# A change to a kernel

A Trainium2 kernel in raw Bass. Each change is traced through the code before it is run; then its result is given, and at the end why.

## The inputs

From the reference program:

~~~python
kernel_name = 'mk_xattn_ffn_d4_seqx_r8_c27f85'
~~~

The reference program's inputs, by name, type and shape:

~~~text
x: float32 [4, 512, 128]
ctx_768: float32 [4, 77, 96]
mask_BxS2_bf1: bool [4, 77]
L0_xattn_Wq: float32 [128, 1024]
L0_xattn_Wk: float32 [96, 1024]
L0_xattn_Wv: float32 [96, 1024]
L0_xattn_Wo: float32 [1024, 128]
L0_xattn_bo: float32 [128]
L0_ffn_gate_w: float32 [8, 128]
L0_ffn_w1: float32 [8, 128, 128]
L0_ffn_w2: float32 [8, 128, 128]
L0_ffn_w3: float32 [8, 128, 128]
L0_ffn_sw1: float32 [128, 128]
L0_ffn_sw2: float32 [128, 128]
L0_ffn_sw3: float32 [128, 128]
L0_ffn_expert_bias: float32 [8]
L1_xattn_Wq: float32 [128, 1024]
L1_xattn_Wk: float32 [96, 1024]
L1_xattn_Wv: float32 [96, 1024]
L1_xattn_Wo: float32 [1024, 128]
L1_xattn_bo: float32 [128]
L1_ffn_Wr: float32 [128, 8]
L1_ffn_norm_w: float32 [8, 128]
L1_ffn_Wg: float32 [8, 128, 256]
L1_ffn_Wu: float32 [8, 128, 256]
L1_ffn_Wd: float32 [8, 256, 128]
L1_ffn_f_norm: float32 [128]
L1_ffn_fWg: float32 [128, 64]
L1_ffn_fWu: float32 [128, 64]
L1_ffn_fWd: float32 [64, 128]
L2_xattn_g_norm: float32 [128]
L2_xattn_null_kv: float32 [2, 64]
L2_xattn_Wq: float32 [128, 1024]
L2_xattn_Wkv: float32 [96, 2048]
L2_xattn_Wout: float32 [1024, 128]
L2_xattn_g_out: float32 [128]
L2_ffn_gate_w: float32 [8, 128]
L2_ffn_lb_bias: float32 [8]
L2_ffn_expert_gate_w: float32 [8, 64, 128]
L2_ffn_expert_up_w: float32 [8, 64, 128]
L2_ffn_expert_down_w: float32 [8, 128, 64]
L2_ffn_shared_gate_w: float32 [128, 128]
L2_ffn_shared_up_w: float32 [128, 128]
L2_ffn_shared_down_w: float32 [128, 128]
L3_xattn_wq: float32 [128, 128]
L3_xattn_bq: float32 [128]
L3_xattn_wk: float32 [128, 96]
L3_xattn_bk: float32 [128]
L3_xattn_wv: float32 [128, 96]
L3_xattn_bv: float32 [128]
L3_xattn_wo: float32 [128, 128]
L3_xattn_bo: float32 [128]
L3_ffn_ln_gamma: float32 [128]
L3_ffn_ln_beta: float32 [128]
L3_ffn_router_w: float32 [8, 128]
L3_ffn_w12: float32 [8, 1024, 128]
L3_ffn_w3: float32 [8, 128, 512]
~~~

## The kernel

This version passes the check below. Parts that the changes do not touch are left out, as marked.

~~~python
from contextlib import ExitStack
import numpy as np
import concourse.bass as bass
from concourse import mybir
F32 = mybir.dt.float32
BF16 = mybir.dt.bfloat16
U8 = mybir.dt.uint8
I32 = mybir.dt.int32
ALU = mybir.AluOpType
ACT = mybir.ActivationFunctionType
AX = mybir.AxisListType
P = 128
B, S, D, CD, NK = 4, 512, 128, 96, 77
T = B * S // P
TPB = S // P
E = 8
NTOK = B * S
LN_EPS = 1e-5
RMS_EPS = 1e-6
# ... lines 20 to 24 left out
PER = [2, 1, 2, 16]
CHUNKS = [8, 8, 8, 1]
HALVES = [2, 1, 2, 2]
LAG = [2, 3, 2, 2]
GROUP = [2, 4, 2, 2]
PEEL = [2, 1, 2, 2]
# ... lines 31 to 36 stand in the diff
F0["end"] = F0["down"] + EB * 128
F1 = dict(gate=0, norm=8, g=17, u=17 + 128, down=17 + 2 * 128)
F1["end"] = F1["down"] + 128
F2 = dict(gate=0, bias=8, g=136, u=136 + 5 * 128, down=136 + 10 * 128)
F2["end"] = F2["down"] + 5 * 128
F3 = dict(gate=0, gamma=8, beta=9, end=10)
FA_COLS = max(F0["end"], F2["end"])
C_ID, C_ONE, C_TRI, C_IOTA, C_BM, C_GO = 0, 128, 256, 384, 512, 528
# ... lines 45 to 55 stand in the diff
STEPS = {l: HID[l] * len(GROUPS[l]) for l in (1, 3)}
# ... lines 57 to 68 stand in the diff
            return ctx.enter_context(nc.sbuf_tensor(name, shape, dt))
        def sem(name):
            return ctx.enter_context(nc.semaphore(name))
        X = sb("X", [P, T, D])
        XTA = sb("XTA", [P, NTOK])
        AW = sb("AW", [P, 4096])
        G = sb("G", [P, B * 16 * KMAX])
        VW = sb("VW", [P, B, 10, D])
        KV = sb("KV", [P, 8, B * NK + 1])
        VB = sb("VB", [P, 8, 2 * PADV + 2 * KMAX])
        FA = sb("FA", [P, FA_COLS])
        FB = sb("FB", [P, F1["end"]])
        FC = sb("FC", [P, F3["end"]])
# ... lines 82 to 85 left out
        RW = sb("RW", [P, 2, T, ROW])
# ... lines 87 to 90 left out
        CN = sb("CN", [P, C_END])
# ... lines 92 to 98 left out
        NH = sb("NH", [P, T])
        ST = sb("ST", [P, T, 6])
        SM = sb("SM", [P, 16, T])
# ... lines 102 to 114 left out
        GS = sb("GS", [P, 2, 512])
        HS = sb("HS", [P, 2, 512])
        RT = sb("RT", [P, 12, T, E])
        RC = sb("RC", [P, 2, 24, E])
        W9 = sb("W9", [P, T, EB])
        S9 = sb("S9", [P, T, EB])
        W2 = sb("W2", [P, 4, E])
        PS = ctx.enter_context(nc.psum_tensor("PS", [P, 8, 512], F32))
        ident = CN[:, C_ID:C_ID + P]
        ones = CN[:, C_ONE:C_ONE + P]
        before = CN[:, C_TRI:C_TRI + P]
        iota = CN[:, C_IOTA:C_IOTA + T * E].rearrange("p (t e) -> p t e", e=E)
        headmask = CN[:, C_BM:C_BM + 16]
# ... lines 128 to 130 left out
        gamma, beta = (FC[:, F3[n]:F3[n] + 1] for n in ("gamma", "beta"))
        x_in, const_in, stored = sem("x_in"), sem("const_in"), sem("stored")
# ... lines 133 to 139 stand in the diff
        xn_ready, xt_ready, xtb_ready = sem("xn_ready"), sem("xt_ready"), sem("xtb_ready")
        q_ready, qtb_ready = sem("q_ready"), sem("qtb_ready")
        score_ready, max_ready, sub_ready, exp_ready = sem("score_ready"), sem("max_ready"), sem("sub_ready"), sem("exp_ready")
        sum_ready, inv_ready, prob_ready = sem("sum_ready"), sem("inv_ready"), sem("prob_ready")
        pt_ready, pte_ready, out_ready, upd_done = sem("pt_ready"), sem("pte_ready"), sem("out_ready"), sem("upd_done")
        o_chain, o_eps, o_rstd = sem("o_chain"), sem("o_eps"), sem("o_rstd")
        zero_made, slots_clear, r_idx, scattered = sem("zero_made"), sem("slots_clear"), sem("r_idx"), sem("scattered")
        ws_in, xs_in, y_out = ([sem(f"{n}{k}") for k in range(2)] for n in ("ws_in", "xs_in", "y_out"))
        xs_blank, ids_set, ids_ready, rows_copied = sem("xs_blank"), sem("ids_set"), sem("ids_ready"), sem("rows_copied")
        xs_turned, xts_ready, y_made, ys_ready = sem("xs_turned"), sem("xts_ready"), sem("y_made"), sem("ys_ready")
        y_back = [sem(f"y_back{b}") for b in range(B)]
        x_acc = sem("x_acc")
        f_xn, f_xt, f_xta, f_gate = sem("f_xn"), sem("f_xt"), sem("f_xta"), sem("f_gate")
        r_chain, r_logit, r_exp, r_count, r_sums, r_done, wn_done = (
            sem("r_chain"), sem("r_logit"), sem("r_exp"), sem("r_count"), sem("r_sums"), sem("r_done"), sem("wn_done"))
        e_up, e_act, e_mul, e_down, e_acc = sem("e_up"), sem("e_act"), sem("e_mul"), sem("e_down"), sem("e_acc")
        t_in, t_up, t_act, t_mul, t_tr, t_ev, t_out, t_upd = (sem(n) for n in (
            "t_in", "t_up", "t_act", "t_mul", "t_tr", "t_ev", "t_out", "t_upd"))
        xres_done, bms_made = sem("xres_done"), sem("bms_made")
        block = ctx.enter_context(nc.Block())
        VB3 = VB[:, :, :].rearrange("p j n -> p (j n)")
# ... lines 161 to 164 left out
        def wait(eng, s, v):
            if isinstance(v, int) and v <= 0:
                return
            eng.wait_ge(s, v)
# ... lines 169 to 203 left out
        def at(start, n):
            return slice(start, start + n) if isinstance(start, int) else bass.ds(start, n)
# ... lines 206 to 220 left out
        def values_made(l):
            return PREP0[l] + sum(prep_counts(l)[:3])
        PREP0 = [sum(sum(prep_counts(m)) for m in range(l)) for l in range(5)]
        @block.sync
        def _(sp):
# ... lines 226 to 248 left out
            def sparse_experts(l):
                G = len(GROUPS[l])
# ... lines 251 to 292 left out
        def _(pe):
            mm = nc.tensor.matmul
            def prep(l, between):
                k, g, v, vw = prep_counts(l)
                n0 = PREP0[l]
# ... lines 298 to 309 left out
                if l < 3:
                    dh = P // PER[l]
                    for h in range(g):
# ... lines 313 to 319 left out
                        mm(PS[:, bk_, 0:n], AW[r:r + dh, 2048 + j * P:2048 + (j + 1) * P], KV[r:r + dh, j, 0:n],
                           start=True, stop=True).then_inc(p_mm, 1)
                between()
                for j in range(v):
                    bk_ = bank()
                    mm(PS[:, bk_, 0:B * NK], AW[0:CD, wide + j * P:wide + (j + 1) * P], CT[:, :], start=True, stop=True).then_inc(p_mm, 1)
            def project_values(l):
# ... lines 327 to 332 left out
                def bank():
                    pe.wait_ge(p_ev, slot[0] - 1)
                    slot[0] += 1
# ... lines 336 to 343 stand in the diff
                                m = rows_of(l, c)
                                r = 8 * KEYS[l] * hf + P * c
                                ws = windows(l, r, m) if l < 3 else [(0, r)]
                                for n, (j, col) in enumerate(ws):
                                    lhs = VB[:, j, col:col + m] if l < 3 else VB3[:, col:col + m]
                                    op = mm(PS[0:m, bk_, (c % 4) * P:(c % 4 + 1) * P], lhs,
                                            AW[:, w0 + j * P:w0 + (j + 1) * P], start=(n == 0), stop=(n == len(ws) - 1))
                            op.then_inc(p_mm, 1)
# ... lines 352 to 450 left out
            def front(l):
                pe.wait_ge(fw_in[l], 16)
                fbuf = {1: FB, 3: FC}.get(l, FA)
# ... lines 454 to 479 left out
            def experts0():
                pe.wait_ge(p_ev, values_made(1))
                pe.wait_ge(r_done, 1)
                def up(t, par, g):
                    n = t * 3 + g
                    if g == 0:
                        pe.wait_ge(t_in, t + 1)
                    wait(pe, t_mul, n - 1)
                    q = (par * 3 + g) % 2
                    mm(PS[:, 2 * q, 0:384], XTB[:, par, :], FA[:, F0["up"] + g * 768:F0["up"] + g * 768 + 384], start=True, stop=True)
                    mm(PS[:, 2 * q + 1, 0:384], XTB[:, par, :], FA[:, F0["up"] + g * 768 + 384:F0["up"] + g * 768 + 768],
                       start=True, stop=True).then_inc(t_up, 1)
# ... lines 492 to 499 left out
                def down(t, par, g):
                    n = t * 3 + g
                    if g == 0:
                            wait_from(pe, stats_done, 2 * T, t - 1)
                    pe.wait_ge(t_ev, n + 1)
                    for k in range(3):
                        e = g * 3 + k
                        op = mm(PS[:, 6 + par, 0:D], PT[:, k, :], FA[:, F0["down"] + e * P:F0["down"] + (e + 1) * P],
                                start=(e == 0), stop=(e == EB - 1))
                    if g == 2:
                        op.then_inc(t_out, 1)
                def before_by_two(t, par, g):
                    return (t, par, 0) if g == 2 else (t - 1, 1 - par, g + 1)
                def body(t, par):
                    for g in range(3):
# ... lines 515 to 517 left out
                        up(t, par, g)
                        if late:
                            down(*before_by_two(t, par, g))
                in_pairs(pe, body)
# ... lines 522 to 536 stand in the diff
                    if n >= 2:
# ... lines 538 to 555 stand in the diff
                    for n in range(N):
                        up(b, n)
                        if n:
                            down(b, n - 1)
                    down(b, N - 1)
                    pe.wait_ge(e_mul, n0 + (b + 1) * N)
                    pe.wait_ge(e_acc, q0 + (b + 1) * Q)
            def sparse_experts(l):
                G, N, H = len(GROUPS[l]), STEPS[l], HID[l]
                steps, r = steps_of(l), ROUND[l]
                n0, g0 = SLOT0[l], GROUP0[l]
                pe.wait_ge(r_done, l + 1)
                if l == 1:
                    pe.wait_ge(p_ev, values_made(2))
                def turn(e, k):
                    pe.wait_ge(xs_in[k], 16 * (E // 2 * r + (e - k) // 2 + 1) if isinstance(e, int) else 8 * (e - k) + 16 * (E // 2 * r + 1))
                    wait(pe, xts_ready, E * r + e)
# ... lines 573 to 577 left out
                def up(e, k, n):
                    g, tiles, before, c = steps[n]
                    q = (k * N + n) % 2
                    if n == 0:
                        pe.wait_ge(xts_ready, E * r + e + 1)
                        pe.wait_ge(ws_in[k], 16 * (E // 2 * r + (e - k) // 2 + 1) if isinstance(e, int) else 8 * (e - k) + 16 * (E // 2 * r + 1))
                    wait(pe, e_mul, n0 + e * N + n - 1)
                    rhs = XTS[:, k, before * P:(before + tiles) * P]
                    mm(PS[:, q, 0:tiles * P], WS[:, k, c * P:(c + 1) * P], rhs, start=True, stop=True)
                    mm(PS[:, 2 + q, 0:tiles * P], WS[:, k, (H + c) * P:(H + c + 1) * P], rhs, start=True, stop=True).then_inc(e_up, 1)
                def down(e, k, n):
                    g, tiles, before, c = steps[n]
                    q = (k * N + n) % 2
                    pe.wait_ge(e_mul, n0 + e * N + n + 1)
                    if c == 0:
                        wait(pe, ys_ready, g0 + e * G + g - 1)
                    for j in range(tiles):
                        op = mm(PS[:, 4 + (k * G + g) % 2, j * P:(j + 1) * P], HS[:, q, j * P:(j + 1) * P],
                                WS[:, k, (2 * H + c) * P:(2 * H + c + 1) * P],
                                start=(c == 0 and j == 0), stop=(c == H - 1), skip_group_check=True)
                    if c == H - 1:
                        op.then_inc(y_made, 1)
# ... lines 600 to 615 left out
            for l in range(4):
# ... lines 617 to 619 left out
                    prep(l + 1, lambda: router(l))
                else:
# ... lines 622 to 629 stand in the diff
                    project_values(l + 1)
        @block.scalar
        def _(act):
            A = nc.scalar.activation
            def prep(l):
                k, g, v, vw = prep_counts(l)
                slot = [PREP0[l]]
                def bank():
                    slot[0] += 1
                    act.wait_ge(p_mm, slot[0])
                    return 6 + (slot[0] - 1) % 2
                bkv = [bk, bv] if l == 3 else [0.0, 0.0]
                def take(dst, src, bias):
                    if l == 3:
# ... lines 644 to 650 stand in the diff
                for h in range(g):
                    b_ = bank()
                    o = 1 if l == 2 else 0
                    dst = gview(l)[:, :, h, o:o + NK]
                    src = PS[:, b_, 0:B * NK].rearrange("p (b k) -> p b k", k=NK)
# ... lines 656 to 659 left out
                    else:
                        A(dst, src, ACT.Copy, scale=float(SCALE[l])).then_inc(p_ev, 1)
                for j in range(v):
                    b_ = bank()
                    take(KV[:, 1 if l == 3 else j, 0:B * NK], PS[:, b_, 0:B * NK], bkv[1]).then_inc(p_ev, 1)
            def project_values(l):
                slot = [values_made(l)]
                def bank():
                    slot[0] += 1
                    act.wait_ge(p_mm, slot[0])
# ... lines 670 to 677 left out
            def attention(l):
                H = HALVES[l]
# ... lines 680 to 744 left out
            def experts0():
                def gate(t, par, g):
# ... lines 747 to 749 left out
                    wait(act, t_mul, n - 1)
# ... lines 751 to 754 left out
                def ev(t, par, g):
                    n = t * 3 + g
                    act.wait_ge(t_tr, n + 1)
                    A(PT[:, 0:3, :], PS[:, 4, 0:384].rearrange("p (c n) -> p c n", n=P), ACT.Copy).then_inc(t_ev, 1)
                act.wait_ge(r_done, 1)
# ... lines 760 to 762 left out
                            ev(*((t, par, 0) if g == 2 else (t - 1, 1 - par, g + 1)))
                        gate(t, par, g)
# ... lines 765 to 779 stand in the diff
                steps, r = steps_of(l), ROUND[l]
                n0, g0 = SLOT0[l], GROUP0[l]
                def turned(e, k):
                    act.wait_ge(xs_turned, E * r + e + 1)
                    wait(act, e_up, n0 + (e - 1) * N)
# ... lines 785 to 793 left out
                def gate(e, k, n):
                    tiles, q = steps[n][1], (k * N + n) % 2
                    act.wait_ge(e_up, n0 + e * N + n + 1)
                    wait(act, e_mul, n0 + e * N + n - 1)
                    A(GS[:, q, 0:tiles * P], PS[:, q, 0:tiles * P], ACT.Gelu if l == 1 else ACT.Silu).then_inc(e_act, 1)
# ... lines 799 to 821 left out
            A(gcol[:, 0:1], g_norm, ACT.Copy, scale=float(SCALE[2])).then_inc(zeroed, 1)
# ... lines 823 to 825 left out
            for l in range(4):
                attention(l)
                front(l)
                router(l)
                if l < 3:
# ... lines 831 to 838 stand in the diff
                    project_values(l + 1)
# ... lines 840 to 857 stand in the diff
                        r = 64 * hh
                        c = PADV + hh * KEYS[2]
                        g.tensor_copy(VB[r:r + 64, :, c:c + 1], CN[r:r + 64, C_COL + 2:C_COL + 3].unsqueeze(1).to_broadcast([64, 8, 1])).then_inc(null_in, 1)
                        pool.wait_ge(null_in, 2 + hh)
                if l == 1:
                    pool.wait_ge(fw_in[1], 16)
                    for o in (F1["g"], F1["u"]):
                        w = FB[:, o:o + P]
                        g.tensor_scalar(w, w, FB[:, F1["norm"] + E:F1["norm"] + EB], None, ALU.mult).then_inc(wn_done, 1)
                if l == 3:
                    g.tensor_scalar(BMS[:, :], headmask, float(SCALE[3]), None, ALU.mult).then_inc(bms_made, 1)
                    pool.wait_ge(bms_made, 1)
                    pool.wait_ge(p_ev, PREP0[3] + 1)
                    for b in range(B):
                        g.tensor_tensor(gview(3)[:, b, :, :], KV[:, 0, b * NK:(b + 1) * NK].unsqueeze(1).to_broadcast([P, 16, NK]),
                                        BMS[:, :].unsqueeze(2).to_broadcast([P, 16, NK]), ALU.mult).then_inc(gk_done, 1)
            def value_blocks(l):
                pool.wait_ge(p_ev, values_made(l))
# ... lines 876 to 900 stand in the diff
                u0 = UNIT0[l]
                def normalise(t, ph, hf):
# ... lines 903 to 906 left out
                    g.tensor_tensor(p, p, RI[:, q, :].unsqueeze(2).to_broadcast([P, 8, KEYS[l]]), ALU.mult).then_inc(prob_ready, 1)
                def o_pow(t, par):
                    pool.wait_ge(o_eps, t + 1)
                    g.tensor_tensor(OR[:, par, :], OE[:, par, :], NH[:, 0:1], ALU.pow).then_inc(o_rstd, 1)
# ... lines 911 to 951 left out
            g.memset(NH[:, :], -0.5).then_inc(nh_made, 1)
# ... lines 953 to 955 left out
            g.tensor_scalar(XS[:, 0, :, D], CN[:, C_SPARE:C_SPARE + SLOT_TILES[3]], float(2 * NTOK), None, ALU.add).then_inc(zero_made, 1)
            g.tensor_copy(RW[:, :, :, D], spare).then_inc(ids_set, 1)
            pool.wait_ge(ids_set, 1)
# ... lines 959 to 967 stand in the diff
                    experts0()
                if l in (1, 3):
# ... lines 970 to 974 left out
        def _(dve):
            v = nc.vector
            links = [0]
            def link(op):
                links[0] += 1
                op.then_inc(r_chain, 1)
                dve.wait_ge(r_chain, links[0])
            def tt(o, a, b_, op):
                return v.tensor_tensor(o, a, b_, op)
            def ts(o, a, s1, s2, op0, op1=None):
                return v.tensor_scalar(o, a, s1, s2, op0, op1) if op1 is not None else v.tensor_scalar(o, a, s1, s2, op0)
            def deviations(stage):
                l = stage // 2
                dve.wait_ge(stats_done, T * (stage + 1))
                m0, m1, q0, q1 = (ST[:, :, i] for i in (1, 4, 2, 5))
                link(tt(SM[:, 1, :], m0, m1, ALU.add))
                link(tt(SM[:, 2, :], q0, q1, ALU.add))
                link(tt(SM[:, 3, :], m0, m1, ALU.subtract))
                link(tt(SM[:, 3, :], SM[:, 3, :], SM[:, 3, :], ALU.mult))
# ... lines 994 to 1011 stand in the diff
                H = HALVES[l]
                t0, u0 = T * l, UNIT0[l]
                K8 = 8 * KEYS[l]
                def x_norm(t, par):
                    wait_from(dve, xt_ready, t0, t - 1)
                    v.tensor_scalar(XN[:, par, :], X[:, t, :], SM[:, 0, at(t, 1)], SM[:, 10, at(t, 1)],
# ... lines 1018 to 1020 left out
                def largest(t, ph, hf):
                    u, q = t * H + hf, (ph * H + hf) % 2
                    dve.wait_ge(score_ready, u0 + u + 1)
                    v.tensor_reduce(MX[:, q, :], scored(q), AX.X, ALU.max).then_inc(max_ready, 1)
                def shift(t, ph, hf):
                    u, q = t * H + hf, (ph * H + hf) % 2
                    dve.wait_ge(max_ready, u0 + u + 1)
                    wait(dve, pt_ready, u0 + u - 3)
# ... lines 1029 to 1085 left out
                    begin_update(t, t % 2)
                    end_update(t, t % 2)
# ... lines 1088 to 1095 stand in the diff
            def top2(src):
                for k, (val, oh) in enumerate(((13, 1), (14, 2))):
                    link(v.tensor_reduce(SM[:, val, :], src, AX.X, ALU.max))
                    link(tt(RT[:, 3, :, :], src, wide(SM[:, val, :]), ALU.is_equal))
                    link(v.scalar_tensor_tensor(out=RT[:, 3, :, :], in0=RT[:, 3, :, :], scalar=-16.0, in1=iota, op0=ALU.mult, op1=ALU.add))
                    link(v.tensor_reduce(SM[:, 15, :], RT[:, 3, :, :], AX.X, ALU.min))
# ... lines 1102 to 1105 left out
            def places():
                v.tensor_tensor(RT[:, 5, :, :], RT[:, 1, :, :], RT[:, 2, :, :], ALU.add).then_inc(r_count, 1)
# ... lines 1108 to 1132 left out
            def router(l):
# ... lines 1134 to 1136 left out
                if l == 0:
                    dve.wait_ge(r_exp, 1)
                    link(ts(RT[:, 0, :, :], RT[:, 0, :, :], 1.0, None, ALU.add))
                    link(v.memset(S9[:, :, E:EB], 1.0))
                    link(v.memset(W9[:, :, E:EB], 1.0))
                    link(v.reciprocal(S9[:, :, 0:E], RT[:, 0, :, :]))
                    link(tt(RT[:, 6, :, :], S9[:, :, 0:E], FA[:, F0["bias"]:F0["bias"] + T * E].rearrange("p (t e) -> p t e", e=E), ALU.add))
                    top2(RT[:, 6, :, :])
                    link(tt(RT[:, 1, :, :], RT[:, 1, :, :], RT[:, 2, :, :], ALU.add))
# ... lines 1146 to 1151 stand in the diff
                    dve.wait_ge(r_exp, 2)
                    link(v.tensor_reduce(SM[:, 1, :], RT[:, 0, :, :], AX.X, ALU.add))
                    link(v.reciprocal(SM[:, 2, :], SM[:, 1, :]))
                    link(tt(RT[:, 6, :, :], RT[:, 0, :, :], wide(SM[:, 2, :]), ALU.mult))
# ... lines 1156 to 1167 left out
                    v.tensor_copy(SM[:, 3, :], SM[:, 1, :]).then_inc(r_done, 1)
                if l == 2:
                    v.tensor_tensor(RT[:, 0, :, :], z, FA[:, F2["bias"]:F2["bias"] + T * E].rearrange("p (t e) -> p t e", e=E), ALU.add).then_inc(r_logit, 1)
# ... lines 1171 to 1189 left out
                    v.tensor_tensor(W9[:, :, 0:E], RT[:, 6, :, :], W2[:, 3, :].unsqueeze(1).to_broadcast([P, T, E]), ALU.mult).then_inc(r_done, 1)
                if l == 3:
# ... lines 1192 to 1197 left out
                    link(tt(SM[:, 3, :], SM[:, 12, :], SM[:, 2, :], ALU.mult))
                    places()
                    slot_rows(3)
                    link(tt(RK[:, 3, 0, :], SM[:, 2, :], RK[:, 0, 0, :], ALU.mult))
# ... lines 1202 to 1209 stand in the diff
                dve.wait_ge(r_done, 1)
                def gated(t, par, g):
# ... lines 1212 to 1214 left out
                    wait(dve, t_tr, n - 1)
# ... lines 1216 to 1220 left out
                def update(t, par):
                    dve.wait_ge(t_out, t + 1)
                    v.tensor_tensor(X[:, t, :], X[:, t, :], PS[:, 6 + par, 0:D], ALU.add).then_inc(t_upd, 1)
                    dve.wait_ge(t_upd, t + 1)
                    stats(t)
                def body(t, par):
                    for g in range(3):
                        if g == 2 and not (isinstance(t, int) and t == 0):
                            update(t - 1, 1 - par)
# ... lines 1230 to 1262 stand in the diff
                def numbers(e, k):
                    dve.wait_ge(xs_in[k], 16 * (E // 2 * r + (e - k) // 2 + 1) if isinstance(e, int) else 8 * (e - k) + 16 * (E // 2 * r + 1))
                    wait(dve, y_out[k], outputs_written(l, k, e - 2))
                    n = SLOT_TILES[l]
                    v.tensor_copy(ID[:, k, 0:n], XS[:, k, 0:n, D]).then_inc(ids_ready, 1)
                def pair(e0):
                    for k in range(2):
                        for n in range(N):
                            cols, q = steps[n][1] * P, (k * N + n) % 2
                            dve.wait_ge(e_act, n0 + (e0 + k) * N + n + 1)
                            v.tensor_tensor(HS[:, q, 0:cols], PS[:, 2 + q, 0:cols], GS[:, q, 0:cols], ALU.mult).then_inc(e_mul, 1)
# ... lines 1274 to 1277 left out
                for b in range(B):
                    dve.wait_ge(y_back[b], 16 * 2 * (r + 1))
                    for k in range(2):
# ... lines 1281 to 1283 left out
                        dve.wait_ge(x_acc, a0 + (2 * b + k + 1) * TPB)
# ... lines 1285 to 1296 left out
            for l in range(4):
# ... lines 1298 to 1301 left out
                router(l)
                if l == 1:
# ... lines 1304 to 1311 stand in the diff
    import concourse.bacc as bacc
    from concourse.bass_utils import run_bass_kernel_spmd
# ... lines 1314 to 1334 left out
    up = np.stack([w1.reshape(P, 3, 384), w3.reshape(P, 3, 384)], 2).reshape(P, -1)
# ... lines 1336 to 1355 left out
        np.eye(P, dtype=f), np.ones((P, P), f), (i[:, None] < i[None, :]).astype(f),
        np.broadcast_to(np.tile(np.arange(E, dtype=f), T), (P, P)),
# ... lines 1358 to 1382 left out
~~~

## The check

Each version is built for the chip and then run in the instruction-level simulator with its race detector on. The run must end, and the outputs must be finite and agree with the reference within bounds. A version can fail by a data race, a semaphore race, a deadlock, NaN or inf, wrong values, a read of memory that it has not written, or a refusal by the build. The simulator fills memory that was never written with NaN and refuses most reads of bytes that still belong to an earlier tile.

## Change 1, to the kernel above

~~~diff
--- before.py
+++ after.py
@@ -31,6 +31,7 @@
 SCALE = [64 ** -0.5, 128 ** -0.5, 64 ** -0.5, 8 ** -0.5]
 KMAX = NK + 1
 UNIT0 = [T * sum(HALVES[:l]) for l in range(4)]
+BLOCKS0 = [B * sum(HALVES[:l]) for l in range(4)]
 PADV = 128
 EB = E + 1
 F0 = dict(gate=0, bias=8, up=136, down=136 + EB * 256)
@@ -45,11 +46,7 @@
 C_COL = 528 + 128
 C_SPARE = C_COL + 6
 C_END = C_SPARE + 2 * T
-PLANS = {
-    1: [(0, [(E, 0, 0, P)])],
-    2: [(c, [(2 * c, 2 * c, 0, 64), (2 * c + 1, 2 * c + 1, 64, P)]) for c in range(4)] + [(4, [(E, E, 0, P)])],
-}
-SUMS = {1: 1, 2: EB}
+PLAN2 = [(c, [(2 * c, 0, 64), (2 * c + 1, 64, P)]) for c in range(4)] + [(4, [(E, 0, P)])]
 HID = {1: 2, 3: 4}
 GROUPS = {1: [4], 3: [3, 2]}
 SLOT_TILES = {l: CAP[l] // P for l in (1, 3)}
@@ -57,12 +54,10 @@
 WCOLS = {l: 3 * HID[l] * P for l in (1, 3)}
 ROW = D + 1
 ROUND = {1: 0, 3: 1}
-UP0 = {1: 0, 2: B + E * STEPS[1]}
-SLOT0 = {1: B, 3: B + E * STEPS[1] + B * len(PLANS[2])}
-DOWN0 = {1: 0, 2: B}
+UP2, DOWN2 = B + E * STEPS[1], B
+SLOT0 = {1: B, 3: UP2 + B * len(PLAN2)}
 GROUP0 = {1: 0, 3: E * len(GROUPS[1])}
-POWS = [1, 1, 1, 2, 2, 1, 1, 2]
-POW0 = [sum(POWS[:s]) for s in range(8)]
+TWICE = (3, 4, 7)
 def fused_decoder_kernel(nc, x, ctxT, mask, consts, rows, aw, fw, ew, slots, made, out):
     with ExitStack() as ctx:
         def sb(name, shape, dt=F32):
@@ -133,7 +128,7 @@
         aw_in = [sem(f"aw_in{l}") for l in range(4)]
         fw_in = [sem(f"fw_in{l}") for l in range(4)]
         zeroed, mask_made, nh_made = sem("zeroed"), sem("mask_made"), sem("nh_made")
-        stats_done, var_ready, pow_ready, rstd_ready = sem("stats_done"), sem("var_ready"), sem("pow_ready"), sem("rstd_ready")
+        stats_done, var_ready, pow_ready = sem("stats_done"), sem("var_ready"), sem("pow_ready")
         p_mm, p_ev, vb_ready = sem("p_mm"), sem("p_ev"), sem("vb_ready")
         half_copied = sem("half_copied")
         vb_zero, null_in, gk_done = sem("vb_zero"), sem("null_in"), sem("gk_done")
@@ -336,8 +331,8 @@
                     return 6 + (slot[0] - 1) % 2
                 w0 = 3072 if l < 3 else 384
                 for b in range(B):
-                    pe.wait_ge(vb_ready, B * l + b + 1)
                     for hf in range(HALVES[l]):
+                        pe.wait_ge(vb_ready, BLOCKS0[l] + b * HALVES[l] + hf + 1)
                         for part in ([0, 1, 2, 3], [4]):
                             bk_ = bank()
                             for c in part:
@@ -522,15 +517,30 @@
                 for g in (1, 2):
                     turn(T - 1, 1, g)
                     down(T - 1, 1, g)
-            def experts(l):
-                plan = PLANS[l]
-                n0, q0 = UP0[l], DOWN0[l]
-                N, Q = len(plan), SUMS[l]
-                fbuf, fo = (FA, F2) if l == 2 else (FB, F1)
-                pe.wait_ge(f_xta, B * (l + 1))
-                pe.wait_ge(r_done, l + 1)
-                if l == 1:
-                    pe.wait_ge(wn_done, 2)
+            def fallback():
+                pe.wait_ge(f_xta, B * 2)
+                pe.wait_ge(r_done, 2)
+                pe.wait_ge(wn_done, 2)
+                def down(b):
+                    pe.wait_ge(e_mul, b + 1)
+                    wait(pe, e_acc, b - 1)
+                    for j in range(TPB):
+                        op = mm(PS[:, 4 + b % 2, j * P:(j + 1) * P], HS[:, b % 2, j * P:(j + 1) * P],
+                                FB[:, F1["down"]:F1["down"] + P], start=(j == 0), stop=True, skip_group_check=True)
+                    op.then_inc(e_down, 1)
+                for b in range(B):
+                    wait(pe, e_mul, b - 1)
+                    rhs = XTA[:, b * S:(b + 1) * S]
+                    mm(PS[:, b % 2, :], FB[:, F1["g"]:F1["g"] + P], rhs, start=True, stop=True)
+                    mm(PS[:, 2 + b % 2, :], FB[:, F1["u"]:F1["u"] + P], rhs, start=True, stop=True).then_inc(e_up, 1)
+                    if b:
+                        down(b - 1)
+                down(B - 1)
+            def experts2():
+                plan, n0, q0 = PLAN2, UP2, DOWN2
+                N, Q = len(plan), EB
+                pe.wait_ge(f_xta, B * 3)
+                pe.wait_ge(r_done, 3)
                 def up(b, n):
                     c = plan[n][0]
                     k = n0 + b * N + n
@@ -538,18 +548,18 @@
                         pe.wait_ge(e_mul, k - 1)
                     rhs = XTA[:, bass.ds(b * S, S)]
                     bkp = n % 2
-                    mm(PS[:, bkp, :], fbuf[:, fo["g"] + c * P:fo["g"] + (c + 1) * P], rhs, start=True, stop=True)
-                    mm(PS[:, 2 + bkp, :], fbuf[:, fo["u"] + c * P:fo["u"] + (c + 1) * P], rhs, start=True, stop=True).then_inc(e_up, 1)
+                    mm(PS[:, bkp, :], FA[:, F2["g"] + c * P:F2["g"] + (c + 1) * P], rhs, start=True, stop=True)
+                    mm(PS[:, 2 + bkp, :], FA[:, F2["u"] + c * P:F2["u"] + (c + 1) * P], rhs, start=True, stop=True).then_inc(e_up, 1)
                 def down(b, n):
                     c, downs = plan[n]
                     k = n0 + b * N + n
                     pe.wait_ge(e_mul, k + 1)
-                    for e, o, lo, hi in downs:
-                        if o >= 2:
-                            pe.wait_ge(e_acc, q0 + b * Q + o - 1)
+                    for e, lo, hi in downs:
+                        if e >= 2:
+                            pe.wait_ge(e_acc, q0 + b * Q + e - 1)
                         for j in range(TPB):
-                            op = mm(PS[:, 4 + o % 2, j * P:(j + 1) * P], HS[lo:hi, n % 2, j * P:(j + 1) * P],
-                                    fbuf[lo:hi, fo["down"] + c * P:fo["down"] + (c + 1) * P],
+                            op = mm(PS[:, 4 + e % 2, j * P:(j + 1) * P], HS[lo:hi, n % 2, j * P:(j + 1) * P],
+                                    FA[lo:hi, F2["down"] + c * P:F2["down"] + (c + 1) * P],
                                     start=(j == 0), stop=True, skip_group_check=True)
                         op.then_inc(e_down, 1)
                 with pe.Fori(0, B) as b:
@@ -622,8 +632,10 @@
                     router(l)
                 if l == 0:
                     experts0()
-                if l in (1, 2):
-                    experts(l)
+                if l == 1:
+                    fallback()
+                if l == 2:
+                    experts2()
                 if l in (1, 3):
                     sparse_experts(l)
                 if l < 3:
@@ -644,7 +656,7 @@
                         return A(dst, src, ACT.Identity, bias=bias)
                     return A(dst, src, ACT.Copy)
                 if l > 0:
-                    act.wait_ge(vb_ready, B * l)
+                    act.wait_ge(vb_ready, BLOCKS0[l])
                 for j in range(k):
                     b_ = bank()
                     take(KV[:, j, 0:B * NK], PS[:, b_, 0:B * NK], bkv[0]).then_inc(p_ev, 1)
@@ -765,15 +777,19 @@
                 in_pairs(act, body)
                 ev(T - 1, 1, 1)
                 ev(T - 1, 1, 2)
-            def experts(l):
-                n0, N = UP0[l], len(PLANS[l])
-                func = ACT.Gelu if l == 1 else ACT.Silu
+            def fallback():
+                for b in range(B):
+                    act.wait_ge(e_up, b + 1)
+                    wait(act, e_mul, b - 1)
+                    A(GS[:, b % 2, :], PS[:, b % 2, :], ACT.Gelu).then_inc(e_act, 1)
+            def experts2():
+                n0, N = UP2, len(PLAN2)
                 with act.Fori(0, B) as b:
                     for n in range(N):
                         act.wait_ge(e_up, n0 + b * N + n + 1)
                         if n >= 2:
                             act.wait_ge(e_mul, n0 + b * N + n - 1)
-                        A(GS[:, n % 2, :], PS[:, n % 2, :], func).then_inc(e_act, 1)
+                        A(GS[:, n % 2, :], PS[:, n % 2, :], ACT.Silu).then_inc(e_act, 1)
                     act.wait_ge(e_mul, n0 + (b + 1) * N)
             def sparse_experts(l):
                 G, N = len(GROUPS[l]), STEPS[l]
@@ -831,8 +847,10 @@
                     prep(l + 1)
                 if l == 0:
                     experts0()
-                if l in (1, 2):
-                    experts(l)
+                if l == 1:
+                    fallback()
+                if l == 2:
+                    experts2()
                 if l in (1, 3):
                     sparse_experts(l)
                 if l < 3:
@@ -840,18 +858,18 @@
         @block.gpsimd
         def _(pool):
             g = nc.gpsimd
-            def powers(l, stage):
-                for n in range(POWS[stage]):
-                    c = POW0[stage] + n
-                    pool.wait_ge(var_ready, c + 1)
-                    g.tensor_tensor(SM[:, 8 + n, :], SM[:, 6 + n, :], NH[:, :], ALU.pow).then_inc(pow_ready, 1)
+            def powers(stage):
+                pool.wait_ge(var_ready, stage + 1)
+                g.tensor_tensor(SM[:, 10, :], SM[:, 6, :], NH[:, :], ALU.pow).then_inc(pow_ready, 1)
+                if stage == 3:
+                    g.tensor_tensor(SM[:, 8, :], SM[:, 7, :], NH[:, :], ALU.pow).then_inc(pow_ready, 1)
             def prep(l):
                 if l < 3:
                     wait(pool, p_ev, PREP0[l])
                     g.memset(VB[:, :, :], 0.0).then_inc(vb_zero, 1)
                     pool.wait_ge(vb_zero, l + 1)
                 if l == 2:
-                    pool.wait_ge(vb_ready, B * 2)
+                    pool.wait_ge(vb_ready, BLOCKS0[2])
                     g.tensor_copy(KV[:, :, B * NK:B * NK + 1], null_k.unsqueeze(1).to_broadcast([P, 8, 1])).then_inc(null_in, 1)
                     pool.wait_ge(null_in, 1)
                     for hh in range(2):
@@ -876,25 +894,29 @@
                 if l == 2:
                     for q in range(2):
                         pool.wait_ge(y_out[q], outputs_written(1, q, E - 2 + q))
+                H = HALVES[l]
                 for b in range(B):
-                    if b:
-                        pool.wait_ge(p_mm, values_made(l) + b * HALVES[l] * 2)
-                    if l < 3:
+                    for hf in range(H):
+                        if b:
+                            pool.wait_ge(p_mm, values_made(l) + ((b - 1) * H + (hf if l < 3 else 1) + 1) * 2)
+                        if l == 3:
+                            w = 8 * NK
+                            g.tensor_tensor(VB3[:, hf * w:(hf + 1) * w].rearrange("p (h k) -> p h k", k=NK),
+                                            KV[:, 1, b * NK:(b + 1) * NK].unsqueeze(1).to_broadcast([P, 8, NK]),
+                                            headmask[:, 8 * hf:8 * hf + 8].unsqueeze(2).to_broadcast([P, 8, NK]), ALU.mult).then_inc(vb_ready, 1)
+                            continue
+                        J = CHUNKS[l] // H
                         for hh in range(PER[l]):
                             dh = P // PER[l]
                             r = dh * hh
                             c = PADV + hh * KEYS[l] + (l == 2)
-                            op = g.tensor_copy(VB[r:r + dh, :, c:c + NK], KV[r:r + dh, :, b * NK:(b + 1) * NK])
+                            op = g.tensor_copy(VB[r:r + dh, hf * J:(hf + 1) * J, c:c + NK], KV[r:r + dh, hf * J:(hf + 1) * J, b * NK:(b + 1) * NK])
                             if hh < PER[l] - 1:
                                 halves[0] += 1
                                 op.then_inc(half_copied, 1)
                                 pool.wait_ge(half_copied, halves[0])
                         op.then_inc(vb_ready, 1)
-                        pool.wait_ge(vb_ready, B * l + b + 1)
-                    else:
-                        g.tensor_tensor(VB3[:, 0:16 * NK].rearrange("p (h k) -> p h k", k=NK),
-                                        KV[:, 1, b * NK:(b + 1) * NK].unsqueeze(1).to_broadcast([P, 16, NK]),
-                                        headmask.unsqueeze(2).to_broadcast([P, 16, NK]), ALU.mult).then_inc(vb_ready, 1)
+                        pool.wait_ge(vb_ready, BLOCKS0[l] + b * H + hf + 1)
             halves = [0]
             def attention(l):
                 H, lag = HALVES[l], LAG[l]
@@ -959,9 +981,9 @@
             prep(0)
             value_blocks(0)
             for l in range(4):
-                powers(l, 2 * l)
+                powers(2 * l)
                 attention(l)
-                powers(l, 2 * l + 1)
+                powers(2 * l + 1)
                 if l < 3:
                     prep(l + 1)
                 if l == 0:
@@ -994,18 +1016,13 @@
                 link(ts(SM[:, 0, :], SM[:, 1, :], 0.5, None, ALU.mult))
                 link(ts(SM[:, 2, :], SM[:, 2, :], 1.0 / D, None, ALU.mult))
                 link(v.scalar_tensor_tensor(out=SM[:, 5, :], in0=SM[:, 3, :], scalar=0.25, in1=SM[:, 2, :], op0=ALU.mult, op1=ALU.add))
-                v.tensor_scalar(SM[:, 6, :], SM[:, 5, :], LN_EPS, None, ALU.add).then_inc(var_ready, 1)
-                dve.wait_ge(pow_ready, POW0[stage] + 1)
-                if POWS[stage] == 1:
-                    link(v.tensor_copy(SM[:, 10, :], SM[:, 8, :]))
-                    return
-                link(tt(SM[:, 3, :], SM[:, 5, :], SM[:, 8, :], ALU.mult))
-                link(tt(SM[:, 3, :], SM[:, 3, :], SM[:, 8, :], ALU.mult))
-                v.tensor_scalar(SM[:, 7, :], SM[:, 3, :], RMS_EPS if stage == 3 else LN_EPS, None, ALU.add).then_inc(var_ready, 1)
-                dve.wait_ge(pow_ready, POW0[stage] + 2)
-                link(tt(SM[:, 10, :], SM[:, 8, :], SM[:, 9, :], ALU.mult))
-                if stage == 3:
-                    link(tt(SM[:, 11, :], SM[:, 7, :], SM[:, 9, :], ALU.mult))
+                if stage not in TWICE:
+                    v.tensor_scalar(SM[:, 6, :], SM[:, 5, :], LN_EPS, None, ALU.add).then_inc(var_ready, 1)
+                else:
+                    link(ts(SM[:, 7, :], SM[:, 5, :], LN_EPS, None, ALU.add))
+                    v.scalar_tensor_tensor(out=SM[:, 6, :], in0=SM[:, 7, :], scalar=RMS_EPS if stage == 3 else LN_EPS, in1=SM[:, 5, :],
+                                           op0=ALU.mult, op1=ALU.add).then_inc(var_ready, 1)
+                dve.wait_ge(pow_ready, stage + 1 + (stage > 3))
             def stats(t):
                 v.bn_stats(ST[:, t, :], X[:, t, :]).then_inc(stats_done, 1)
             def attention(l):
@@ -1088,8 +1105,8 @@
             def front(l):
                 if l == 2:
                     dve.wait_ge(x_acc, 2 * T)
-                with dve.Fori(0, T) as t:
-                    v.tensor_scalar(RW[:, 0, t, 0:D], X[:, t, :], SM[:, 0, at(t, 1)], SM[:, 10, at(t, 1)],
+                for t in range(T):
+                    v.tensor_scalar(RW[:, 0, t, 0:D], X[:, t, :], SM[:, 0, t:t + 1], SM[:, 10, t:t + 1],
                                     ALU.subtract, ALU.mult).then_inc(f_xn, 1)
             def wide(a):
                 return a.unsqueeze(2).to_broadcast([P, T, E])
@@ -1146,6 +1163,9 @@
                     link(tt(RT[:, 1, :, :], RT[:, 1, :, :], S9[:, :, 0:E], ALU.mult))
                     v.tensor_tensor(W9[:, :, 0:E], RT[:, 1, :, :], S9[:, :, 0:E], ALU.mult).then_inc(r_done, 1)
                 if l == 1:
+                    dve.wait_ge(pow_ready, 5)
+                    link(tt(SM[:, 11, :], SM[:, 8, :], SM[:, 10, :], ALU.mult))
+                    link(tt(SM[:, 11, :], SM[:, 11, :], SM[:, 6, :], ALU.mult))
                     link(tt(RT[:, 0, :, :], z, wide(SM[:, 11, :]), ALU.mult))
                     link(v.tensor_reduce(SM[:, 1, :], RT[:, 0, :, :], AX.X, ALU.max))
                     v.tensor_tensor(RT[:, 0, :, :], RT[:, 0, :, :], wide(SM[:, 1, :]), ALU.subtract).then_inc(r_logit, 1)
@@ -1202,8 +1222,8 @@
                     v.tensor_tensor(RK[:, 3, 1, :], SM[:, 3, :], RK[:, 0, 1, :], ALU.mult).then_inc(r_done, 1)
             def residual():
                 dve.wait_ge(r_done, 2)
-                with dve.Fori(0, T) as t:
-                    v.tensor_scalar(X[:, t, :], X[:, t, :], SM[:, 2, at(t, 1)], SM[:, 1, at(t, 1)],
+                for t in range(T):
+                    v.tensor_scalar(X[:, t, :], X[:, t, :], SM[:, 2, t:t + 1], SM[:, 1, t:t + 1],
                                     ALU.mult, ALU.subtract).then_inc(xres_done, 1)
                 dve.wait_ge(xres_done, T)
             def experts0():
@@ -1230,33 +1250,38 @@
                         gated(t, par, g)
                 in_pairs(dve, body)
                 update(T - 1, 1)
-            def experts(l):
-                plan = PLANS[l]
-                n0, q0 = UP0[l], DOWN0[l]
-                N, Q = len(plan), SUMS[l]
-                dve.wait_ge(r_done, l + 1)
+            def weigh(b, e, bank_, count):
+                dve.wait_ge(e_down, count)
+                for j in range(TPB):
+                    t = b * TPB + j
+                    op = v.scalar_tensor_tensor(out=X[:, t, :], in0=PS[:, bank_, j * P:(j + 1) * P],
+                                                scalar=W9[:, t, e:e + 1], in1=X[:, t, :], op0=ALU.mult, op1=ALU.add)
+                op.then_inc(e_acc, 1)
+                dve.wait_ge(e_acc, count)
+            def fallback():
+                for b in range(B):
+                    dve.wait_ge(e_act, b + 1)
+                    v.tensor_tensor(HS[:, b % 2, :], PS[:, 2 + b % 2, :], GS[:, b % 2, :], ALU.mult).then_inc(e_mul, 1)
+                    if b:
+                        weigh(b - 1, E, 4 + (b - 1) % 2, b)
+                weigh(B - 1, E, 4 + (B - 1) % 2, B)
+            def experts2():
+                plan, n0, q0 = PLAN2, UP2, DOWN2
+                N = len(plan)
+                dve.wait_ge(r_done, 3)
                 def gated(b, n):
                     dve.wait_ge(e_act, n0 + b * N + n + 1)
                     v.tensor_tensor(HS[:, n % 2, :], PS[:, 2 + n % 2, :], GS[:, n % 2, :], ALU.mult).then_inc(e_mul, 1)
-                def weigh(b, e, o):
-                    dve.wait_ge(e_down, q0 + b * Q + o + 1)
-                    for j in range(TPB):
-                        t = b * TPB + j
-                        op = v.scalar_tensor_tensor(out=X[:, t, :], in0=PS[:, 4 + o % 2, j * P:(j + 1) * P],
-                                                    scalar=W9[:, t, e:e + 1], in1=X[:, t, :], op0=ALU.mult, op1=ALU.add)
-                    op.then_inc(e_acc, 1)
-                    dve.wait_ge(e_acc, q0 + b * Q + o + 1)
                 with dve.Fori(0, B) as b:
                     for n in range(N):
                         gated(b, n)
                         if n:
-                            for e, o, lo, hi in plan[n - 1][1]:
-                                weigh(b, e, o)
-                    for e, o, lo, hi in plan[N - 1][1]:
-                        weigh(b, e, o)
-                    if l == 2:
-                        for j in range(TPB):
-                            stats(b * TPB + j)
+                            for e, lo, hi in plan[n - 1][1]:
+                                weigh(b, e, 4 + e % 2, q0 + b * EB + e + 1)
+                    for e, lo, hi in plan[N - 1][1]:
+                        weigh(b, e, 4 + e % 2, q0 + b * EB + e + 1)
+                    for j in range(TPB):
+                        stats(b * TPB + j)
             def sparse_experts(l):
                 N, steps, n0 = STEPS[l], steps_of(l), SLOT0[l]
                 r = ROUND[l]
@@ -1304,8 +1329,10 @@
                     residual()
                 if l == 0:
                     experts0()
-                if l in (1, 2):
-                    experts(l)
+                if l == 1:
+                    fallback()
+                if l == 2:
+                    experts2()
                 if l in (1, 3):
                     sparse_experts(l)
 def kernel(**inputs):
~~~

### Trace

1. Hunks in order.
 - Constants: `BLOCKS0` is new. `PLAN2`, `UP2`, `DOWN2` and `TWICE` replace `PLANS`, `SUMS`, `UP0`, `DOWN0`, `POWS` and `POW0`.
 - Semaphore `rstd_ready` is dropped.
 - PE `project_values`: the `vb_ready` wait moves to each half.
 - PE: `experts` splits into `fallback` (banks 0-5, `HS`, `FB`, `XTA`) and `experts2`.
 - ACT: the `vb_ready` wait in `prep`; `fallback` and `experts2` (`GS`).
 - Pool: `powers` writes `SM[:, 10]` and `SM[:, 8]`; `prep(2)` wait; `value_blocks` works by half of `VB`.
 - DVE: `deviations`; `front` and `residual` as Python loops; `router(1)` builds `SM[:, 11]`; shared `weigh`; `fallback`; `experts2`.

2. Constants. HALVES [2,1,2,2] with B = 4 gives `BLOCKS0` = [0, 8, 12, 20]. `UP2 = B + E * STEPS[1]` = 4 + 16 = 20, and `SLOT0[3]` = 20 + 20 = 40, as before. `DOWN2` = 4 equals the four fallback sums. `e_up`, `e_act`, `e_mul`, `e_down` and `e_acc` each gain 4 in the fallback, so later offsets hold.

3. `vb_ready` counts. Pool increments once per (b, hf): layer 0 makes 1..8, layer 1 makes 9..12, layer 2 makes 13..20, layer 3 makes 21..28. PE waits `BLOCKS0[l] + b * HALVES[l] + hf + 1`: layer 2, b=1, hf=0 gives 15, the third increment of that layer. ACT `prep(1)` waits 8 before overwriting `KV`, and `prep(3)` waits 20: all copies of the previous layer. Pool `prep(2)` waits 12. All agree.

4. Can Pool overwrite a half that PE still reads? PE makes two `p_mm` increments per half (parts [0..3] and [4]). For b=1, hf=0, H=2, Pool waits `values_made + 2`: half (0,0) finished. For b=3, hf=1 it waits `values_made + 12`: six halves, ending with (2,1). A half covers rows `8 * KEYS[l] * hf` onward, eight heads, so with PER 2 it lies in chunks 4hf..4hf+3; the copy writes `hf*J:(hf+1)*J` with J = 4. Layer 1 has J = 8 and H = 1. Bodies of `rows_of` and `windows` are left out; `PS[0:m, ...]` with m depending on l and c fits a last piece cut at the half (616 - 512 = 104 rows), but that is not printed. No cycle arises: Pool at (1,0) needs PE's (0,0), which needs only the layer's first increment.

5. Within a half, `half_copied` orders hh=0 before hh=1, and `halves[0]` counts every trip, so doubling the trips stays consistent. The last `op` raises `vb_ready`. In layer 2 the copies start at column offset 1, leaving the null column that `prep` wrote. `KV` slices use the same partitions and chunks as the destination.

6. Layer 3 writes `VB3[:, hf*616:(hf+1)*616]`; the two writes are disjoint, so `continue` skipping the trailing wait does no harm. For b ≥ 1 both halves wait `((b-1)*2 + 2)*2`, all of block b-1. PE half 0 reads columns from 0 and half 1 from 616. With pieces ending at the half no unwritten column is touched. `headmask[:, 8*hf:8*hf+8]` selects the matching heads.

7. `powers` and `deviations`. `var_ready` now rises once per stage; Pool waits stage+1. `pow_ready` rises once per stage plus once more at stage 3: after stage 3's first pow it is 4, after the second 5, after stage 4 it is 6, after stage 7 it is 9. DVE waits `stage + 1 + (stage > 3)`: 4 at stage 3, 6 at stage 4, 9 at stage 7. Correct.

8. The algebra. Old: r1 = (v+eps)^-.5, then r2 = (v·r1² + eps2)^-.5, `SM[10]` = r1·r2. New `SM[6]` = (v+eps)·eps2 + v, and its -.5 power is r1·r2. Old `SM[11]` was sqrt(v·r1² + eps2). New: r1 · SM6^-.5 · SM6 = sqrt(SM6/(v+eps)), the same. `TWICE` (3,4,7) matches the 2s in old `POWS`.

9. Hazards on `SM`. Does Pool overwrite `SM[:, 10]` under a DVE reader? Printed readers `x_norm`, `front` and `router(1)` are on DVE before the next stage's `var_ready` increment, and the Trainium skill gives VectorE a strict FIFO queue; several `link` waits also lie between. Stage 3's second pow reads `SM[7]` and writes `SM[8]` while DVE goes on with `front(1)`. `router(1)` waits `pow_ready` 5 before reading `SM[8]`, and stage 4 rewrites `SM[7]` only afterwards. `SM[7]` itself was waited through `link` before `var_ready`. The reads after `link` in the `SM[11]` chain are fenced, which matters because the skill's VectorE page says DRAIN does not make a same-engine read-after-write safe. The printed lines rewrite `SM[6]` only in `deviations`; left-out router lines cannot be checked.

10. `fallback` on PE. Order: up0, up1, down0, up2, down1, up3, down2, down3. up2 waits `e_mul` 1, so bank 0 (ACT) and bank 2 (DVE) are free; up3 waits 2. down2 waits `e_mul` 3 and `e_acc` 1, releasing bank 4; down3 waits 4 and 2. Every wait is met by earlier instructions of the other engines: DVE does gated0, gated1, weigh0, gated2, weigh1, gated3, weigh2, weigh3.

11. New banks 1, 3 and 5. The old layer 1 plan had N = 1, so only banks 0, 2 and 4 were used. Could older readers of 1 or 3 still run at up1, which has no `e_mul` wait? PE waits `r_done` 2, raised on DVE after the router, which itself waits `r_exp` 2 from ACT. Thus DVE's and ACT's attention and front reads are behind it. What ACT does next, `prep(2)`, uses banks 6 and 7. Bank 5 at down1 follows `e_mul` 2, later still. Closed.

12. `GS[b%2]`: ACT b=2 waits `e_mul` 1. `HS[b%2]`: DVE gated(2) follows weigh(0), which waited `e_down` 1, so PE has finished reading `HS[0]`.

13. Removed closing waits. The old PE loop ended with `e_mul` and `e_acc` waits, the old ACT loop with an `e_mul` wait. Does sparse layer 1 now overrun the fallback? First up waits `e_mul` n0 - 1 = 3: banks 0 and 2, last used by b=2, are free. n=1 waits 4. ACT's gates wait 3 and 4 the same way. The first down writes bank 4 with no effective `ys_ready` wait, but it waits `e_mul` 5, DVE's first sparse multiply, issued after `weigh(3)`, whose last line is `dve.wait_ge(e_acc, count)` with 4. Banks 4 and 5 are therefore read out. The same wait on `e_down` 4 protects `HS`. `turn`'s bank is in left-out lines; the `values_made(2)` wait on `p_ev` and the use of 0-5 elsewhere point to 6 and 7.

14. DVE `fallback` has no `r_done` wait, but `residual()` before it waits `r_done` 2 and `xres_done` T. `W9[:, t, E]` was set under `link`. `weigh` waits its own `e_acc` before touching `X` again.

15. `experts2`: o equalled e in the old plan, so bank `4 + e % 2`, wait `q0 + b*EB + e - 1` and count `q0 + b*EB + e + 1` are unchanged; per-batch closing waits on PE and ACT stay printed. Static `front` and `residual` loops keep 16 increments each and the same slices. Operands stay legal: Pool touches only SBUF.

16. Weighing. No fault is met. The riskiest access is sparse layer 1's first write to bank 4 without the removed `e_acc` wait, closed by `pe.wait_ge(e_mul, n0 + e * N + n + 1)` behind DVE's `e_acc` 4 wait. Second is the half-by-half rewrite of `VB`, resting partly on the unprinted `rows_of`. The forecast is that the version passes.

Verdict before the run: it passes the check (chance of passing: 88 in 100).

### Result

The version passed the check.

## Why change 1 passed

A near version failed with a data race:

~~~text
PsumBankConflict: PSUM bank conflict (core 0): Activation READ(PS) and the earlier PE WRITE(PS) both use PSUM bank 0, partitions 0-31, and nothing orders them: the earlier instruction is PE instruction #1293 and engine Activation is only synchronized with PE instructions through #1292.
Prior Instruction I-1952 :  PE Matmult out=[dt.float32@PS_set:[[4096, 128], [1, 512]]] in=[dt.float32@XTA_set+512:[[2048, 128], [1, 512]], dt.float32@FB_set+17:[[401, 128], [1, 128]]] start_tensor_calc=True stop_tensor_calc=True tile_size=(128, 128) tile_position=(0, 0) 
[cut]
~~~

From that version to this one (the hunks that bear on the fault; 6 others are left out):

~~~diff
--- before.py
+++ after.py
@@ -523,13 +518,28 @@
                     turn(T - 1, 1, g)
                     down(T - 1, 1, g)
-            def experts(l):
-                plan = PLANS[l]
-                n0, q0 = UP0[l], DOWN0[l]
-                N, Q = len(plan), SUMS[l]
-                fbuf, fo = (FA, F2) if l == 2 else (FB, F1)
-                pe.wait_ge(f_xta, B * (l + 1))
-                pe.wait_ge(r_done, l + 1)
-                if l == 1:
-                    pe.wait_ge(wn_done, 2)
+            def fallback():
+                pe.wait_ge(f_xta, B * 2)
+                pe.wait_ge(r_done, 2)
+                pe.wait_ge(wn_done, 2)
+                def down(b):
+                    pe.wait_ge(e_mul, b + 1)
+                    wait(pe, e_acc, b - 1)
+                    for j in range(TPB):
+                        op = mm(PS[:, 4 + b % 2, j * P:(j + 1) * P], HS[:, b % 2, j * P:(j + 1) * P],
+                                FB[:, F1["down"]:F1["down"] + P], start=(j == 0), stop=True, skip_group_check=True)
+                    op.then_inc(e_down, 1)
+                for b in range(B):
+                    wait(pe, e_mul, b - 1)
+                    rhs = XTA[:, b * S:(b + 1) * S]
+                    mm(PS[:, b % 2, :], FB[:, F1["g"]:F1["g"] + P], rhs, start=True, stop=True)
+                    mm(PS[:, 2 + b % 2, :], FB[:, F1["u"]:F1["u"] + P], rhs, start=True, stop=True).then_inc(e_up, 1)
+                    if b:
+                        down(b - 1)
+                down(B - 1)
+            def experts2():
+                plan, n0, q0 = PLAN2, UP2, DOWN2
+                N, Q = len(plan), EB
+                pe.wait_ge(f_xta, B * 3)
+                pe.wait_ge(r_done, 3)
                 def up(b, n):
                     c = plan[n][0]
@@ -539,25 +549,18 @@
                     rhs = XTA[:, bass.ds(b * S, S)]
                     bkp = n % 2
-                    mm(PS[:, bkp, :], fbuf[:, fo["g"] + c * P:fo["g"] + (c + 1) * P], rhs, start=True, stop=True)
-                    mm(PS[:, 2 + bkp, :], fbuf[:, fo["u"] + c * P:fo["u"] + (c + 1) * P], rhs, start=True, stop=True).then_inc(e_up, 1)
+                    mm(PS[:, bkp, :], FA[:, F2["g"] + c * P:F2["g"] + (c + 1) * P], rhs, start=True, stop=True)
+                    mm(PS[:, 2 + bkp, :], FA[:, F2["u"] + c * P:F2["u"] + (c + 1) * P], rhs, start=True, stop=True).then_inc(e_up, 1)
                 def down(b, n):
                     c, downs = plan[n]
                     k = n0 + b * N + n
                     pe.wait_ge(e_mul, k + 1)
-                    for e, o, lo, hi in downs:
-                        if o >= 2:
-                            pe.wait_ge(e_acc, q0 + b * Q + o - 1)
+                    for e, lo, hi in downs:
+                        if e >= 2:
+                            pe.wait_ge(e_acc, q0 + b * Q + e - 1)
                         for j in range(TPB):
-                            op = mm(PS[:, 4 + o % 2, j * P:(j + 1) * P], HS[lo:hi, n % 2, j * P:(j + 1) * P],
-                                    fbuf[lo:hi, fo["down"] + c * P:fo["down"] + (c + 1) * P],
+                            op = mm(PS[:, 4 + e % 2, j * P:(j + 1) * P], HS[lo:hi, n % 2, j * P:(j + 1) * P],
+                                    FA[lo:hi, F2["down"] + c * P:F2["down"] + (c + 1) * P],
                                     start=(j == 0), stop=True, skip_group_check=True)
                         op.then_inc(e_down, 1)
-                if l == 1:
-                    for b in range(B):
-                        up(b, 0)
-                        if b:
-                            down(b - 1, 0)
-                    down(B - 1, 0)
-                    return
                 with pe.Fori(0, B) as b:
                     for n in range(N):
@@ -773,7 +778,11 @@
                 ev(T - 1, 1, 1)
                 ev(T - 1, 1, 2)
-            def experts(l):
-                n0, N = UP0[l], len(PLANS[l])
-                func = ACT.Gelu if l == 1 else ACT.Silu
+            def fallback():
+                for b in range(B):
+                    act.wait_ge(e_up, b + 1)
+                    wait(act, e_mul, b - 1)
+                    A(GS[:, b % 2, :], PS[:, b % 2, :], ACT.Gelu).then_inc(e_act, 1)
+            def experts2():
+                n0, N = UP2, len(PLAN2)
                 with act.Fori(0, B) as b:
                     for n in range(N):
@@ -1240,31 +1251,36 @@
                 in_pairs(dve, body)
                 update(T - 1, 1)
-            def experts(l):
-                plan = PLANS[l]
-                n0, q0 = UP0[l], DOWN0[l]
-                N, Q = len(plan), SUMS[l]
-                dve.wait_ge(r_done, l + 1)
+            def weigh(b, e, bank_, count):
+                dve.wait_ge(e_down, count)
+                for j in range(TPB):
+                    t = b * TPB + j
+                    op = v.scalar_tensor_tensor(out=X[:, t, :], in0=PS[:, bank_, j * P:(j + 1) * P],
+                                                scalar=W9[:, t, e:e + 1], in1=X[:, t, :], op0=ALU.mult, op1=ALU.add)
+                op.then_inc(e_acc, 1)
+                dve.wait_ge(e_acc, count)
+            def fallback():
+                for b in range(B):
+                    dve.wait_ge(e_act, b + 1)
+                    v.tensor_tensor(HS[:, b % 2, :], PS[:, 2 + b % 2, :], GS[:, b % 2, :], ALU.mult).then_inc(e_mul, 1)
+                    if b:
+                        weigh(b - 1, E, 4 + (b - 1) % 2, b)
+                weigh(B - 1, E, 4 + (B - 1) % 2, B)
+            def experts2():
+                plan, n0, q0 = PLAN2, UP2, DOWN2
+                N = len(plan)
+                dve.wait_ge(r_done, 3)
                 def gated(b, n):
                     dve.wait_ge(e_act, n0 + b * N + n + 1)
                     v.tensor_tensor(HS[:, n % 2, :], PS[:, 2 + n % 2, :], GS[:, n % 2, :], ALU.mult).then_inc(e_mul, 1)
-                def weigh(b, e, o):
-                    dve.wait_ge(e_down, q0 + b * Q + o + 1)
-                    for j in range(TPB):
-                        t = b * TPB + j
-                        op = v.scalar_tensor_tensor(out=X[:, t, :], in0=PS[:, 4 + o % 2, j * P:(j + 1) * P],
-                                                    scalar=W9[:, t, e:e + 1], in1=X[:, t, :], op0=ALU.mult, op1=ALU.add)
-                    op.then_inc(e_acc, 1)
-                    dve.wait_ge(e_acc, q0 + b * Q + o + 1)
                 with dve.Fori(0, B) as b:
                     for n in range(N):
                         gated(b, n)
                         if n:
-                            for e, o, lo, hi in plan[n - 1][1]:
-                                weigh(b, e, o)
-                    for e, o, lo, hi in plan[N - 1][1]:
-                        weigh(b, e, o)
-                    if l == 2:
-                        for j in range(TPB):
-                            stats(b * TPB + j)
+                            for e, lo, hi in plan[n - 1][1]:
+                                weigh(b, e, 4 + e % 2, q0 + b * EB + e + 1)
+                    for e, lo, hi in plan[N - 1][1]:
+                        weigh(b, e, 4 + e % 2, q0 + b * EB + e + 1)
+                    for j in range(TPB):
+                        stats(b * TPB + j)
             def sparse_experts(l):
                 N, steps, n0 = STEPS[l], steps_of(l), SLOT0[l]
~~~

The place easiest to break is the fallback's second gate product, `mm(PS[:, b % 2, :], ...)` at b=1. Its `wait(pe, e_mul, b - 1)` has value 0 and is skipped, so PE may issue it while Activation still reads b=0's product. It is safe because b=1 goes to banks 1 and 3. At b=2, when banks 0 and 2 return, the wait needs `e_mul` 1; that multiply follows Activation's read through `e_act` and itself reads bank 2.

The near version unrolled the loop as `up(b, 0)` inside `experts`. With n always 0, `bkp = n % 2` was always 0 and `if n >= 2` never waited. The message names a PE write with input `XTA_set+512`, the b=1 block, and `FB_set+17`, which is `F1["g"]`. Activation is synchronized only through #1292; the write is #1293, in bank 0.

The rule is the PSUM page's: two engines need ordering per bank and quadrant. The kernel before the change also kept bank 0, but its Fori body ended with `pe.wait_ge(e_mul, n0 + (b + 1) * N)`.

On a chip. No chip run of this version is shown, and a pass in the simulator leaves that open.

The trace in hindsight. The forecast was right. Steps 10 to 13 decided it: step 10 gives up2's `e_mul` 1 wait, and step 11 clears the unwaited up1 in banks 1 and 3. The pass settles, in the simulator, the doubts over banks 1, 3 and 5, the removed closing waits and the half-wise `VB` rewrite. Steps 4 and 6 rested on the unprinted `rows_of` and `windows`, step 9 on unprinted router lines, and step 13 guessed banks 6 and 7 for `turn`.

To carry over. When a loop that ended each trip with a wait is overlapped, check that the bank index follows the variable that now advances, and that the reuse wait is not guarded by one that stays at 0.
